# A change to a kernel

A Trainium2 kernel in raw Bass. Each change is traced through the code before it is run; then its result is given, and at the end why.

## The inputs

From the reference program:

~~~python
kernel_name = 'mk_prb_d2_jaxref_r8_4517a7'
~~~

The reference program's inputs, by name, type and shape:

~~~text
L0_attn_h: float32 [16, 256, 128]
L0_attn_Wqvk: float32 [128, 384]
L0_attn_Wo: float32 [128, 128]
L0_ffn_router_w: float32 [8, 128]
L0_ffn_router_b: float32 [8]
L0_ffn_W: float32 [8, 128, 256]
L0_ffn_V: float32 [8, 128, 256]
L0_ffn_W_out: float32 [8, 256, 128]
L1_attn_Wq: float32 [8, 16, 16]
L1_attn_Wk: float32 [8, 16, 16]
L1_attn_Wv: float32 [8, 16, 16]
L1_attn_W1: float32 [128, 128]
L1_attn_W2: float32 [128, 128]
L1_attn_gn_w: float32 [128]
L1_attn_gn_b: float32 [128]
L1_ffn_Wr: float32 [128, 8]
L1_ffn_br: float32 [8]
L1_ffn_W1: float32 [8, 128, 512]
L1_ffn_b1: float32 [8, 512]
L1_ffn_W2: float32 [8, 512, 128]
L1_ffn_b2: float32 [8, 128]
~~~

## The kernel

This version passes the check below. Parts that the changes do not touch are left out, as marked.

~~~python
from contextlib import ExitStack
import concourse.bass as bass
from concourse import mybir
F32 = mybir.dt.float32
F32R = mybir.dt.float32r
BF16 = mybir.dt.bfloat16
U32 = mybir.dt.uint32
ALU = mybir.AluOpType
ACT = mybir.ActivationFunctionType
AX = mybir.AxisListType
ds = bass.ds
P = 128
B, S, D = 16, 256, 128
N = B * S
NT = N // P
TB = S // P
EPS = 1e-5
H0, HD0 = 16, 8
H1, HD1 = 8, 16
E = 8
FH0 = 256
CAP = 256
# ... lines 23 to 29 stand in the diff
TOP_P = 0.8
NEG = -1e30
# ... lines 32 to 40 stand in the diff
BLK = 512
NB = N // BLK
TPB = BLK // P
ARRIVE = (0, 2, 4, 10, B)
# ... lines 45 to 47 left out
def build(nc, a, out):
    ctx = ExitStack()
    with ctx:
        def sb(name, shape, dt=F32, where=ctx):
            return where.enter_context(nc.sbuf_tensor(name, shape, dt))
        def sem(name):
            return ctx.enter_context(nc.semaphore(name))
# ... lines 55 to 63 left out
        ident_h = sb("ident_h", [P, P], BF16)
        mask_qk = sb("mask_qk", [P, P], BF16)
        mask_kq = sb("mask_kq", [P, P], BF16)
        before = sb("before", [P, P], BF16)
# ... lines 68 to 81 left out
        eps = sb("eps", [P, 1])
# ... lines 83 to 89 stand in the diff
        v_all = sb("v_all", [P, NT, H0 + 1, HD0], where=era)
        logits0 = sb("logits0", [P, NT, E], where=era)
# ... lines 92 to 94 left out
        rb0 = sb("rb0", [P, E], where=era)
        w_o = sb("w_o", [P, D], where=era)
        zero = sb("zero", [P, 512], where=era)
        places = sb("places", [P, P + 2 * NT + 1], where=era)
# ... lines 99 to 106 left out
        ones_t = sb("ones_t", [P, NT], where=era)
# ... lines 108 to 113 stand in the diff
        y_sb = xg
# ... lines 115 to 121 left out
        m8 = sb("m8", [P, 2, GH, TB], where=era)
        m_neg = sb("m_neg", [2 * GH, 4, P], BF16, where=era)
        q_st = sb("q_st", [P, PAIRS, 2 * GH, S], BF16, where=era)
        k_st = sb("k_st", [P, PAIRS, 2 * GH, S], BF16, where=era)
# ... lines 126 to 133 left out
        with ExitStack() as part:
            stats1 = sb("stats1", [P, NT, 6], where=part)
# ... lines 136 to 143 stand in the diff
        gT = sb("gT", [P, 2 * P], where=era)
# ... lines 145 to 182 left out
        ps = ctx.enter_context(nc.psum_tensor("ps", [P, 8, 512], F32))
# ... lines 184 to 199 left out
        v_put = sem("v_put")
# ... lines 201 to 208 stand in the diff
        v_here = sem("v_here")
        rden_done = sem("rden_done")
        wvn_done, wo_mm, at_put, x_attn, x1_done = (sem(n) for n in ("wvn_done", "wo_mm", "at_put", "x_attn", "x1_done"))
        out_done = sem("out_done")
        rows_marked, tiles_marked, tiles_known, slots_mm = (sem(n) for n in ("rows_marked", "tiles_marked", "tiles_known", "slots_mm"))
        expert_rows, xgt_mm, xgt_put = (sem(n) for n in ("expert_rows", "xgt_mm", "xgt_put"))
# ... lines 215 to 221 stand in the diff
        qk1_mm, qk1_scaled, qk1_hi, qk1_res, qk1_mid, qk1_lo = (
# ... lines 223 to 241 left out
        def num(g): return g[0] * RING + g[1]
        def div(g, by): return g[0] * (RING // by) + g[1] // by
# ... lines 244 to 262 stand in the diff
            return not known(g) or num(g) >= n
# ... lines 264 to 267 left out
        def within(g, total):
            return not known(g) or num(g) < total
# ... lines 270 to 272 left out
        def known_block(j): return j if isinstance(j, int) else None
# ... lines 274 to 280 left out
        def run_sequences(eng, step, peel=0):
# ... lines 282 to 302 left out
        TAIL0 = 4
        TAIL1 = 7
        SUMS = 5
        PARTS = 8
# ... lines 307 to 310 left out
        def ps_s(c): return ps[:, c, :]
        def ps_st(c): return ps[:, 3 + c, :]
        def ahead_of_all(g): return known(g) and num(g) == 1
        ps_o = ps[:, 6, 0:S]
# ... lines 315 to 321 stand in the diff
        def _(sp):
            for c, part_in in enumerate(x_in):
                tiles = slice(ARRIVE[c] * TB, ARRIVE[c + 1] * TB)
                sp.dma_start(x[:, tiles, :], a["h"][:, tiles, :]).then_inc(part_in, 16)
# ... lines 326 to 378 left out
            def clear(c):
                rows = y_tok.rearrange("(p r) d -> p (r d)", p=P).rearrange("p (c n k) -> p c n k", c=CLEARS, k=512)
                sp.dma_start(rows[:, c], zero[:, :].unsqueeze(1).broadcast_to([P, 2 * N * D // P // CLEARS // 512, 512])).then_inc(cleared, 16)
            def bring_experts(k, brought):
                sp.wait_ge(y_out, SLOTS // P * 16)
# ... lines 384 to 390 stand in the diff
                    load_expert(0, num(g) - 2)
                    load_expert(1, num(g) - 2)
                if known(g) and num(g) == E + 2:
# ... lines 394 to 409 stand in the diff
            def load_first(e):
                sp.dma_start(w1_first[:, :], a["w1_first"][:, ds(e, 1), :].rearrange("p o f -> p (o f)")).then_inc(first_in, 16)
# ... lines 412 to 444 left out
            for b in range(B - 4, B):
                keep_parts1(b, b % 4)
                for n, after in ((2, B - 4), (3, B - 1)):
                    if b == after:
                        sp.wait_ge(qk1_stored[n], 32)
# ... lines 450 to 456 stand in the diff
                    load_sequence(div(far, 2), at(far, RING) // 2, stack1_in[at(far, RING) // 2])
# ... lines 458 to 501 left out
        def _(pool):
# ... lines 503 to 523 left out
            def put_values(b, u):
                for t in range(TB):
                    last = nc.gpsimd.tensor_copy(v_ring[:, u, t, :, 0:HD0],
                                                 v_all[:, ds(b * TB + t, 1), 0:H0, :].rearrange("p o h d -> p (o h) d"))
                last.then_inc(v_here, 1)
# ... lines 529 to 540 stand in the diff
                                            in_offset=bass.IndirectOffsetOnAxis(ap=tok_in[:, c:c + 1], axis=0)).then_inc(expert_rows, 16)
            def give_back(e):
                pool.wait_ge(y_put, e + 1)
# ... lines 544 to 563 stand in the diff
# ... lines 564 to 617 left out
            def add_expert(j, e):
                pool.wait_ge(yv, j * E + e + 1)
                if e:
                    if e > 1:
                        pool.wait_ge(summed, j * (E - 1) + e - 1)
                    nc.gpsimd.tensor_tensor(acc[:, :], acc[:, :], yt[:, e % 2, :], ALU.add).then_inc(summed, 1)
# ... lines 624 to 633 left out
        def _(act):
# ... lines 635 to 668 left out
            def negate_max(g):
                act.wait_ge(mtr_done, num(g) + 1)
                if past(g, 4):
                    act.wait_ge(mrow_in[at(g, 4)], div(g, 4) * 16)
                nc.scalar.activation(m_neg[:, at(g, 4), :], ps_m, ACT.Copy, scale=-1.0).then_inc(mneg_done, 1)
            def evacuate(g):
# ... lines 675 to 677 left out
                nc.scalar.activation(o_ring[:, at(g, 2), :], ps_o, ACT.Copy).then_inc(o_evac, 1)
            def put_heads0(b, u):
                act.wait_ge(wv_mm, b + 1)
                if not isinstance(b, int) or b >= 2:
                    act.wait_ge(wo_mm, b - 1)
                nc.scalar.activation(wvn[:, u, :], ps_wv, ACT.Copy).then_inc(wvn_done, 1)
            wait_kept(act, 1)
# ... lines 685 to 704 stand in the diff
                for c in range(SLOTS // 512):
                    act.wait_ge(xgt_mm, c + 1)
                    nc.scalar.activation(xgT[:, c * 512:(c + 1) * 512], ps[:, c, :], ACT.Copy).then_inc(xgt_put, 1)
# ... lines 708 to 715 left out
# ... lines 716 to 724 stand in the diff
# ... lines 725 to 784 left out
            def evacuate1(g):
                act.wait_ge(pv1_done, num(g) + 1)
                if past(g, 2):
                    act.wait_ge(turned1, num(g) - 1)
# ... lines 789 to 795 stand in the diff
                b = due(g, 5)
                if b is not None:
# ... lines 798 to 841 left out
        def _(dve):
# ... lines 843 to 899 left out
            def then(instruction):
                step[0] += 1
                instruction.then_inc(routed, 1)
                dve.wait_ge(routed, step[0])
# ... lines 904 to 910 stand in the diff
                    then(nc.vector.scalar_tensor_tensor(out=left, in0=picked[:, 0, :, :], scalar=-3e38, in1=logits0[:, :, :],
                                                        op0=ALU.mult, op1=ALU.add))
                best = r_s[:, 2 + c, 0, :]
                then(nc.vector.tensor_reduce(best, left, AX.X, ALU.max))
                then(nc.vector.tensor_tensor(r_a[:, 0, :, :], left, best.unsqueeze(2).broadcast_to(by_expert), ALU.is_equal))
            def pick_first(c):
                then(nc.vector.tensor_tensor(r_a[:, 1, :, :], r_a[:, 0, :, :], rank_e[:, 1, :].unsqueeze(1).broadcast_to(by_expert), ALU.mult))
                then(nc.vector.tensor_reduce(r_s[:, 4, 0, :], r_a[:, 1, :, :], AX.X, ALU.max))
                last = nc.vector.tensor_tensor(picked[:, c, :, :], r_a[:, 1, :, :], r_s[:, 4, 0, :].unsqueeze(2).broadcast_to(by_expert), ALU.is_equal)
                then(last)
                if c:
                    nc.vector.tensor_tensor(chosen[:, :, :], picked[:, 0, :, :], picked[:, 1, :, :], ALU.add).then_inc(counted, 1)
                    nc.vector.tensor_tensor(r_s[:, 0, 0, :], r_s[:, 3, 0, :], r_s[:, 2, 0, :], ALU.subtract).then_inc(pick_d, 1)
# ... lines 924 to 929 left out
            place, expert, row, tile_of, second = (r_s[:, k, :, :] for k in (3, 4, 5, 6, 7))
# ... lines 931 to 942 left out
            def index_in():
                nc.vector.tensor_reduce(place, r_a[:, :, :, :], AX.X, ALU.add)
                then(nc.vector.tensor_reduce(expert, r_b[:, :, :, :], AX.X, ALU.add))
# ... lines 946 to 951 stand in the diff
                some = slice(n * 2 * NT // MARKS, (n + 1) * 2 * NT // MARKS)
                shape = [P, 2 * NT // MARKS, P]
                nc.vector.tensor_tensor(of_row[:, some, :], row.rearrange("p c t -> p (c t)")[:, some].unsqueeze(2).broadcast_to(shape),
                                        places[:, 0:P].unsqueeze(1).broadcast_to(shape), ALU.is_equal).then_inc(rows_marked, 1)
            def index_out():
                dve.wait_ge(slots_mm, 1)
                whole, empty, beyond, less = (tok[:, k, :] for k in range(4))
                then(nc.vector.tensor_copy(less, ps_slots[:, ST:2 * ST]))
                then(nc.vector.scalar_tensor_tensor(out=whole, in0=less, scalar=float(P), in1=ps_slots[:, 0:ST], op0=ALU.mult, op1=ALU.add))
                nc.vector.tensor_scalar(empty, whole, 0.5, NOWHERE, ALU.is_lt, ALU.mult)
# ... lines 962 to 973 stand in the diff
                then(nc.vector.scalar_tensor_tensor(out=w_v, in0=rb1_s[:, 0:H1].unsqueeze(2).broadcast_to([P, H1, HD1]), scalar=-1.0 / HD1,
                                                    in1=w_v, op0=ALU.mult, op1=ALU.add))
            def split_layer1(parts, src):
                hi, lo = parts
                then(nc.vector.tensor_copy(r32(hi[:, :]), src))
                nc.vector.tensor_tensor(r32(lo[:, :]), src, hi[:, :], ALU.subtract).then_inc(consts_ready, 1)
            def row_max(g):
# ... lines 981 to 1046 stand in the diff
                dve.wait_ge(o_turned, num(g) + 1)
                if k == 0 and past(g, 8):
                    dve.wait_ge(wv_mm, div(g, GPB0) - 1)
                heads = ps_tok.rearrange("p (t h r) -> p t h r", t=TB, h=GH)
                nc.vector.reciprocal(rden[:, at(g, 2), :, :], heads[:, :, :, HD0]).then_inc(inverted, 1)
                dve.wait_ge(inverted, num(g) + 1)
                nc.vector.tensor_tensor(wv_tok[:, u, :, k * GH * HD0:(k + 1) * GH * HD0].rearrange("p t (h d) -> p t h d", h=GH),
# ... lines 1054 to 1082 stand in the diff
                        dve.wait_ge(gated, e)
                    nc.vector.tensor_tensor(act_t[:, :, :].rearrange("p c t -> p (c t)"), ps[:, 2 + e % 2, :],
                                            act_s[:, :, :].rearrange("p c t -> p (c t)"), ALU.mult).then_inc(gate_s, 1)
# ... lines 1086 to 1088 left out
                    nc.vector.tensor_tensor(act_g[:, e % 2, :, :].rearrange("p c t -> p (c t)"), ps[:, e % 2, :],
                                            act_t[:, :, :].rearrange("p c t -> p (c t)"), ALU.mult).then_inc(gated, 1)
                    if e == 2:
                        centre_values()
                    if e == 3:
# ... lines 1094 to 1100 stand in the diff
                dve.wait_ge(rstd_ready, 2 * B + 2 * n - 1)
                nc.vector.scalar_tensor_tensor(out=shift[:, tiles], in0=moments[:, tiles, 0], scalar=-1.0, in1=rstd[:, tiles],
                                               op0=ALU.mult, op1=ALU.mult).then_inc(rstd_ready, 1)
# ... lines 1104 to 1129 left out
                    shift_of(2, LATE)
# ... lines 1131 to 1137 stand in the diff
                    if past(g, 2):
                        dve.wait_ge(pv1_done, num(g) - 1)
                    nc.vector.tensor_tensor(sc[:, u, 0:2, :].rearrange("p c (h t) -> p (c h) t", h=GH),
                                            ps[:, 3 * u:3 * u + 2, :].rearrange("p c (h t) -> p (c h) t", h=GH),
                                            upto[:, :].unsqueeze(1).broadcast_to([P, 2 * GH, P]), ALU.mult).then_inc(masked, 1)
# ... lines 1143 to 1257 left out
        def _(pe):
# ... lines 1259 to 1280 left out
            pe.wait_ge(consts_ready, 5)
# ... lines 1282 to 1303 stand in the diff
                last.then_inc(s_done, 1)
            def turn_max(g):
# ... lines 1306 to 1317 stand in the diff
                qs, ks = (st[0:R0 + 1, r // 2, (r % 2) * GH:(r % 2) * GH + GH, :] for st in (q_st, k_st))
                if past(g, 1):
# ... lines 1320 to 1341 stand in the diff
                    pe.wait_ge(o_evac, num(g))
                    pe.wait_ge(wv_put, num(g))
                for h in range(GH):
# ... lines 1345 to 1350 stand in the diff
                                            start=False, stop=True, skip_group_check=True)
# ... lines 1352 to 1393 stand in the diff
                last.then_inc(slots_mm, 1)
            def turn_out(g):
                pe.wait_ge(o_evac, num(g) + 1)
                for t in range(TB):
                    last = nc.tensor.transpose(ps_tok[:, t * P:(t + 1) * P], o_ring[:, at(g, 2), t * P:(t + 1) * P], ident[:, :])
                last.then_inc(o_turned, 1)
# ... lines 1400 to 1411 left out
            def middle():
# ... lines 1413 to 1440 left out
                for e in range(E):
                    if e + 1 < E:
# ... lines 1443 to 1449 stand in the diff
                pe.wait_ge(xl_put, b + 1)
# ... lines 1451 to 1522 left out
            def hidden(j, m):
# ... lines 1524 to 1530 left out
                if known_block(j) != 0 or m >= 4:
# ... lines 1532 to 1538 stand in the diff
# ... lines 1539 to 1623 left out
    at = np.arange(P)
# ... lines 1625 to 1668 left out
~~~

## The check

Each version is built for the chip and then run in the instruction-level simulator with its race detector on. The run must end, and the outputs must be finite and agree with the reference within bounds. A version can fail by a data race, a semaphore race, a deadlock, NaN or inf, wrong values, a read of memory that it has not written, or a refusal by the build. The simulator fills memory that was never written with NaN and refuses most reads of bytes that still belong to an earlier tile. The race detector takes semaphore waits and drains, with what follows from them, as order. Queue order serves between TensorE's matmuls and transposes, except in the row-tile case below; on another engine it does not order a compute instruction's write after an earlier compute instruction's read, whatever the distance. It also counts as data races, when nothing orders them, two engines on one PSUM bank and 32-partition quadrant, reads included; two matmuls from different row tiles of one tiling mode into one bank and quadrant; and two Pool instructions in which different Q7 cores both read or both write the same 16 partitions, the cores being counted from each operand's start partition. A wait on an engine's compute instruction covers its earlier compute instructions. Most reads of SBUF or PSUM bytes last written under another tensor's name are refused, padding included.

## Change 1, to the kernel above

~~~diff
--- before.py
+++ after.py
@@ -23,7 +23,7 @@
 SLOTS = E * CAP
 ST = SLOTS // P
 NOWHERE = 2e6
-MARKS = 8
+MARKS = 16
 CLEARS = 8
 FH1 = 512
 FC = FH1 // P
@@ -32,9 +32,15 @@
 GH = 4
 G0 = B * H0 // GH
 G1 = B * H1 // GH
-MIDDLE = 3
+MIDDLE = 4
 GPB0 = H0 // GH
 RING = 8
+COUNT = 4
+MARK = 10
+FIND = 20
+COLLECTS = 24
+GIVES = MIDDLE * RING
+BRING = GIVES + RING
 PAIRS = RING // 2
 R0 = 9 * HD0
 R1 = 8 * HD1
@@ -83,7 +89,6 @@
         warm = sb("warm", [P, 1])
         rb1_s = sb("rb1_s", [P, H1])
         gates = sb("gates", [P, NT, E])
-        pick_p = sb("pick_p", [P, 2, NT])
         era = ExitStack()
         w1_raw = sb("w1_raw", [P, 2 * P + PROJ1], where=era)
         y_top = sb("y_top", [P, NT, D], where=era)
@@ -108,6 +113,10 @@
         tok_in = sb("tok_in", [P, ST], U32, where=era)
         tok_out = sb("tok_out", [P, ST], U32, where=era)
         tok = sb("tok", [P, 4, ST], where=era)
+        pick_p = sb("pick_p", [P, 2, NT], where=era)
+        r_rest = sb("r_rest", [P, 2 * NT], where=era)
+        p_parts = sb("p_parts", [P, 3, 2 * NT], BF16, where=era)
+        p_slot = sb("p_slot", [P, ST], where=era)
         y_more = sb("y_more", [P, NT, D], where=era)
         xg = y_more[:, 0:ST, :]
         xgT = y_more[:, ST:NT, :].rearrange("p t c -> p (t c)")
@@ -136,8 +145,8 @@
             o_ring = sb("o_ring", [P, 2, S], where=part)
             probs = sb("probs", [P, 2, 3, 512], where=part)
             in_tile = sb("in_tile", [P, 2 * NT, ST], BF16, where=part)
-            of_tile = sb("of_tile", [P, 2 * NT, 2, ST], BF16, where=part)
-            of_row = sb("of_row", [P, 2 * NT, P], BF16, where=part)
+            of_tile = sb("of_tile", [P, 2 * NT, 5, ST], BF16, where=part)
+            of_row = y_top.rearrange("p t d -> p (t d)").bitcast(BF16).rearrange("p (n r) -> p n r", r=P)
         era.close()
         era = ExitStack()
         x_hl = sb("x_hl", [P, 2, N], where=era)
@@ -201,8 +210,10 @@
         ones_row = sem("ones_row")
         qk_stored = [sem(f"qk_stored{v}") for v in range(4)]
         stack_in = [sem(f"stack_in{r}") for r in range(PAIRS)]
+        early_done, early_max = sem("early_done"), sem("early_max")
         s_done, max_done, mtr_done, mneg_done = sem("s_done"), sem("max_done"), sem("mtr_done"), sem("mneg_done")
         mrow_in = [sem(f"mrow_in{r}") for r in range(4)]
+        early_cut, late_cut = sem("early_cut"), sem("late_cut")
         st_done, exp_done, pv_done, o_evac = sem("st_done"), sem("exp_done"), sem("pv_done"), sem("o_evac")
         o_turned, wv_put, wv_mm = sem("o_turned"), sem("wv_put"), sem("wv_mm")
         inverted = sem("inverted")
@@ -215,7 +226,7 @@
         up_mm, sig_done, gate_s, gated, down_mm, y_put = (sem(n) for n in ("up_mm", "sig_done", "gate_s", "gated", "down_mm", "y_put"))
         routed, counted, indexed, pick_d, pick_e = (sem(n) for n in ("routed", "counted", "indexed", "pick_d", "pick_e"))
         gathered = [sem(f"gathered{u}") for u in range(2)]
-        cleared, y_out, last_rows = sem("cleared"), sem("y_out"), sem("last_rows")
+        cleared, y_out = sem("cleared"), sem("y_out")
         x1_half = sem("x1_half")
         xh_put, xl_put = sem("xh_put"), sem("xl_put")
         p1_mm = sem("p1_mm")
@@ -244,19 +255,27 @@
         def plus(g, k): return g[0], g[1] + k
         def at(g, size): return g[1] % size
         def known(g): return isinstance(g[0], int)
-        def run_slots(eng, total, slot, middle=None, peel=1, tail=0):
-            for n in range(peel * RING):
+        def run_groups(slot, middle=None, tail=0):
+            for n in range(G0 + tail):
+                if n == MIDDLE * RING and middle is not None:
+                    middle()
                 slot((0, n))
-            last = total // RING - 1
-            stretches = [(peel, last)] if middle is None else [(peel, MIDDLE), (MIDDLE, MIDDLE + 1), (MIDDLE + 1, last)]
-            for k, (first, end) in enumerate(stretches):
-                if k == 1:
-                    middle()
-                with eng.Fori(first, end) as i:
-                    for r in range(RING):
-                        slot((i, r), late=k == 2)
+        def run_slots(eng, total, slot, tail=0):
+            for n in range(RING):
+                slot((0, n))
+            with eng.Fori(1, total // RING - 1) as i:
+                for r in range(RING):
+                    slot((i, r))
             for n in range(total - RING, total + tail):
-                slot((0, n), late=True)
+                slot((0, n))
+        def pair_added(b):
+            return BRING + 2 + b if b != 12 else 4 * b + 8
+        def pair_counted(b):
+            return BRING + 4 + b if b < 12 else 4 * b + 10 - 2 * (b > 12) if b < B - 1 else 4 * b + 7
+        def by_table(g):
+            return known(g) and COLLECTS <= num(g) < GIVES + RING
+        def cut(g):
+            return num(g) + 1 - (0 if known(g) and num(g) < COLLECTS else GIVES + RING - COLLECTS)
         def half_ring(g, after):
             return (g[1] - after) // 2 % 2
         def past(g, n):
@@ -315,7 +334,7 @@
         ps_tok = ps[:, 6, S:2 * S]
         ps_wv = ps[:, 7, P:P + S]
         ps_m = ps[0:2 * GH, 7, 0:P]
-        ps_slots = ps[:, 7, P + S:P + S + 2 * ST]
+        ps_slots = ps[:, 7, P + S:P + S + 5 * ST]
         def ps_count(n): return ps[:, 6 + n, S:2 * S]
         qk_rows = qk_parts.rearrange("b c i (d a h) t -> b c (i d) a (h t)", d=HD0, a=2)
         @block.sync
@@ -384,7 +403,7 @@
                 for c, y in enumerate((y_top, y_more)):
                     sp.dma_start(y[:, ds(k * (NT // 8), NT // 8), :],
                                  y_tok[ds(k * (N // 8) + c * N, N // 8)].rearrange("(t p) d -> p t d", p=P)).then_inc(brought, 16)
-            def slot(g, late=False):
+            def slot(g):
                 if within(plus(g, 2), G0):
                     move_max(plus(g, 2))
                 if known(g) and 0 <= num(g) - 2 < E:
@@ -394,16 +413,15 @@
                     sp.wait_ge(zeroed, 5)
                 if known(g) and 0 <= num(g) - E - 2 < CLEARS:
                     clear(num(g) - E - 2)
-                if late and not known(g) and g[1] % GPB0 == 0:
-                    bring_experts(div(plus(g, -(MIDDLE + 1) * RING), GPB0), gathered[g[1] // GPB0 % 2])
-                if known(g) and num(g) in (G0 - RING, G0 - RING + 2):
-                    bring_experts((num(g) - (G0 - RING)) // 2 + 6, last_rows)
+                if 0 <= num(g) - BRING < 16 and num(g) % 2 == 0:
+                    k = (num(g) - BRING) // 2
+                    bring_experts(k, gathered[k % 2])
                 if g[1] % 2 == 1 and within(plus(g, 7), G0):
                     far = plus(g, 7)
                     sp.wait_ge(st_done, num(g) + 1)
                     load_pair(div(far, GPB0), at(far, GPB0) // 2, at(far, RING) // 2)
-            run_slots(sp, G0, slot, lambda: None, peel=2)
-            sp.wait_ge(x1_done, 2)
+            run_groups(slot)
+            sp.wait_ge(x1_done, 8)
             sp.dma_start(gam[:, :, :], a["gam"]).then_inc(late_in, 16)
             def load_raw(name, e, u):
                 sp.dma_start(w_raw[:, u, :], a[name][:, ds(e, 1), :].rearrange("p o f -> p (o f)")).then_inc(raw_in[u], 16)
@@ -450,7 +468,7 @@
                         load_sequence(n, n, stack1_in[n])
             for v in range(4):
                 sp.wait_ge(qk1_stored[v], 16 * (B // 4 + 1))
-            def slot(g, late=False):
+            def slot(g):
                 if g[1] % 2 == 1 and within(plus(g, 7), G1):
                     far = plus(g, 7)
                     sp.wait_ge(s1_done, num(g) + 1)
@@ -529,12 +547,21 @@
             pool.wait_ge(v_put, B + CREDIT)
             for u in range(2):
                 put_values(u, u)
-            def mark_tiles():
+            def mark_tiles(n):
                 pool.wait_ge(tiles_marked, 1)
-                nc.gpsimd.tensor_tensor(of_tile[:, :, 0, :], in_tile[:, :, :],
-                                        places[:, P + 2 * NT:].unsqueeze(2).broadcast_to([P, 2 * NT, ST]), ALU.mult).then_inc(tiles_known, 1)
-                nc.gpsimd.tensor_tensor(of_tile[:, :, 1, :], in_tile[:, :, :],
-                                        places[:, P:P + 2 * NT].unsqueeze(2).broadcast_to([P, 2 * NT, ST]), ALU.mult).then_inc(tiles_known, 1)
+                some = slice(n % 2 * NT, n % 2 * NT + NT)
+                what = (places[:, P + 2 * NT:].broadcast_to([P, NT]), places[:, P + some.start:P + some.stop],
+                        p_parts[:, 0, some], p_parts[:, 1, some], p_parts[:, 2, some])[n // 2]
+                nc.gpsimd.tensor_tensor(of_tile[:, some, n // 2, :], in_tile[:, some, :], what.unsqueeze(2).broadcast_to([P, NT, ST]), ALU.mult)\
+                  .then_inc(tiles_known, 1)
+            def add_experts(b):
+                pool.wait_ge(gathered[b // 2 % 2], b // 4 * 32 + 32)
+                if b <= 12:
+                    pool.wait_ge(x_attn, b + 1)
+                tiles = x[:, b * TB:(b + 1) * TB, :]
+                for c, y in enumerate((y_top, y_more)):
+                    pool.wait_ge(x1_half, b * 2 + c)
+                    nc.gpsimd.tensor_tensor(tiles, tiles, y[:, b * TB:(b + 1) * TB, :], ALU.add).then_inc(x1_half, 1)
             def collect(first, end):
                 for c in range(first, end):
                     pool.indirect_dma_start(out=xg[:, c, :], out_offset=None, in_=x_rows,
@@ -544,20 +571,32 @@
                 for c in range(2 * e, 2 * e + 2):
                     pool.indirect_dma_start(out=y_tok, out_offset=bass.IndirectOffsetOnAxis(ap=tok_out[:, c:c + 1], axis=0),
                                             in_=y_sb[:, c, :], in_offset=None, bounds_check=2 * N - 1, oob_is_err=False).then_inc(y_out, 16)
-            for b in range(B - 2):
-                pool.wait_ge(pv_done, (b + 1) * GPB0)
-                put_values(b + 2, b % 2)
-                if b == 0:
-                    mark_tiles()
-                if b == 2:
+            def cut_off(tiles, done):
+                nc.gpsimd.affine_select(tiles, tiles, pattern=[[0, GH], [1, P]], compare_op=ALU.is_ge, fill=0.0, base=0, channel_multiplier=-1)\
+                  .then_inc(done, 1)
+            def slot(g):
+                if within(g, G0) and not by_table(g):
+                    pool.wait_ge(exp_done, num(g) + 1)
+                    cut_off(probs[:, at(g, 2), 1:3, :].rearrange("p c (h k) -> p (c h) k", h=2)[:, :, 0:P], early_cut)
+                    cut_off(probs[:, at(g, 2), 0, :].rearrange("p (h k) -> p h k", h=GH), late_cut)
+                if g[1] % GPB0 == 1 and past(g, GPB0 + 1) and within(plus(g, GPB0 - 1), G0):
+                    pool.wait_ge(pv_done, num(g) - 1)
+                    put_values(div(plus(g, GPB0 - 1), GPB0), (g[1] // GPB0 + 1) % 2)
+                if 0 <= num(g) - MARK < 10:
+                    mark_tiles(num(g) - MARK)
+                if known(g) and num(g) == COLLECTS:
                     pool.wait_ge(indexed, 1)
                     wait_kept(pool, 1)
-                if b in (2, 3):
-                    collect((b - 2) * ST // 2, (b - 1) * ST // 2)
-                if b == MIDDLE * RING // GPB0 - 1:
+                if known(g) and COLLECTS <= num(g) < COLLECTS + ST // 2:
+                    collect(2 * (num(g) - COLLECTS), 2 * (num(g) - COLLECTS) + 2)
+                if known(g) and num(g) == GIVES:
                     pool.wait_ge(cleared, CLEARS * 16)
-                    for e in range(E):
-                        give_back(e)
+                if known(g) and GIVES <= num(g) < GIVES + E:
+                    give_back(num(g) - GIVES)
+                for b in range(B):
+                    if pair_added(b) == num(g):
+                        add_experts(b)
+            run_groups(slot, tail=TAIL0)
             def low1(b, v):
                 pool.wait_ge(qk1_mid, b + 1)
                 nc.gpsimd.tensor_tensor(qk1_p[:, v, :, 2, :], qk1_rest[:, v % 2, :, :], qk1_p[:, v, :, 1, :], ALU.subtract).then_inc(qk1_lo, 1)
@@ -685,20 +724,20 @@
             act.wait_ge(qk_lo, B + CREDIT)
             for n in range(2):
                 negate_max((0, n))
-            def slot(g, late=False):
-                if within(plus(g, 2), G0):
-                    negate_max(plus(g, 2))
+            def slot(g):
+                if g[1] % GPB0 == 2 and past(g, 6):
+                    put_heads0(div(plus(g, -6), GPB0), 1 - g[1] // GPB0 % 2)
                 if within(g, G0):
                     act.wait_ge(st_done, num(g) + 1)
                     if past(g, 2):
                         act.wait_ge(pv_done, num(g) - 1)
                     nc.scalar.activation(probs[:, at(g, 2), :, :], ps[:, 3:6, :], ACT.Exp, scale=float(D) ** -0.5)\
                       .then_inc(exp_done, 1)
-                if g[1] % GPB0 == 2 and past(g, 6):
-                    put_heads0(div(plus(g, -6), GPB0), 1 - g[1] // GPB0 % 2)
+                if within(plus(g, 2), G0):
+                    negate_max(plus(g, 2))
                 if past(g, 1) and within(plus(g, -1), G0):
                     evacuate(plus(g, -1))
-                if known(g) and num(g) == 1:
+                if num(g) == COUNT + 1:
                     act.wait_ge(pick_d, 1)
                     nc.scalar.activation(r_s[:, 1, 0, :], r_s[:, 0, 0, :], ACT.Exp).then_inc(pick_e, 1)
             def middle():
@@ -716,9 +755,10 @@
                 put_down(E - 1)
             def put_down(e):
                 act.wait_ge(down_mm, e + 1)
-                nc.scalar.activation(y_sb[:, 2 * e:2 * e + 2, :].rearrange("p c d -> p (c d)"), ps[:, 4 + e % 2, 0:2 * D], ACT.Copy)\
-                  .then_inc(y_put, 1)
-            run_slots(act, G0, slot, middle, peel=2, tail=TAIL0)
+                for c in range(2 * e, 2 * e + 2):
+                    last = nc.scalar.activation(y_sb[:, c, :], ps[:, 4 + e % 2, (c - 2 * e) * D:(c - 2 * e + 1) * D], ACT.Copy, scale=p_slot[:, c:c + 1])
+                last.then_inc(y_put, 1)
+            run_groups(slot, middle, TAIL0)
             def deviation1(n, tiles):
                 act.wait_ge(var_ready, n)
                 nc.scalar.activation(std[:, tiles], var[:, tiles], ACT.Sqrt).then_inc(std_ready, 1)
@@ -789,7 +829,7 @@
                 nc.scalar.activation(o1_ring[:, at(g, 2), :], ps_o1, ACT.Copy).then_inc(o1_evac, 1)
             act.wait_ge(lg1_put, B + CREDIT)
             act.wait_ge(late_in, 11 * 16)
-            def slot(g, late=False):
+            def slot(g):
                 u = at(g, 2)
                 if known(g) and num(g) == 1:
                     act.wait_ge(qk1_lo, B + CREDIT)
@@ -904,7 +944,8 @@
             by_expert = [P, NT, E]
             dve.wait_ge(v_put, B + CREDIT)
             dve.wait_ge(w_in, 5 * 16)
-            then(nc.vector.tensor_tensor(logits0[:, :, :], v_all[:, :, H0, :], rb0[:, :].unsqueeze(1).broadcast_to(by_expert), ALU.add))
+            def add_router_bias():
+                then(nc.vector.tensor_tensor(logits0[:, :, :], v_all[:, :, H0, :], rb0[:, :].unsqueeze(1).broadcast_to(by_expert), ALU.add))
             def mark_best(c):
                 left = r_b[:, 0, :, :] if c else logits0[:, :, :]
                 if c:
@@ -946,6 +987,7 @@
                 then(nc.vector.tensor_scalar(second, place, P - 0.5, None, ALU.is_gt))
                 nc.vector.scalar_tensor_tensor(out=row, in0=second, scalar=float(-P), in1=place, op0=ALU.mult, op1=ALU.add)
                 then(nc.vector.scalar_tensor_tensor(out=tile_of, in0=expert, scalar=float(CAP // P), in1=second, op0=ALU.mult, op1=ALU.add))
+            def mark_tiles():
                 nc.vector.tensor_tensor(in_tile[:, :, :], tile_of.rearrange("p c t -> p (c t)").unsqueeze(2).broadcast_to([P, 2 * NT, ST]),
                                         places[:, 0:ST].unsqueeze(1).broadcast_to([P, 2 * NT, ST]), ALU.is_equal).then_inc(tiles_marked, 1)
             def mark_rows(n):
@@ -962,12 +1004,20 @@
                 then(nc.vector.tensor_scalar(beyond, whole, N + 0.5, float(N), ALU.is_gt, ALU.mult))
                 nc.vector.scalar_tensor_tensor(out=tok_out[:, :], in0=whole, scalar=-1.0, in1=empty, op0=ALU.add, op1=ALU.add)
                 then(nc.vector.scalar_tensor_tensor(out=less, in0=whole, scalar=-1.0, in1=beyond, op0=ALU.add, op1=ALU.subtract))
-                nc.vector.tensor_scalar(tok_in[:, :], less, 0.0, None, ALU.max).then_inc(indexed, 1)
+                then(nc.vector.tensor_scalar(tok_in[:, :], less, 0.0, None, ALU.max))
+                then(nc.vector.tensor_copy(p_slot[:, :], ps_slots[:, 2 * ST:3 * ST]))
+                then(nc.vector.tensor_tensor(p_slot[:, :], p_slot[:, :], ps_slots[:, 3 * ST:4 * ST], ALU.add))
+                nc.vector.tensor_tensor(p_slot[:, :], p_slot[:, :], ps_slots[:, 4 * ST:5 * ST], ALU.add).then_inc(indexed, 1)
             def weigh_experts():
                 dve.wait_ge(pick_e, 1)
                 then(nc.vector.tensor_scalar(r_s[:, 2, 0, :], r_s[:, 1, 0, :], 1.0, None, ALU.add))
                 then(nc.vector.reciprocal(pick_p[:, 0, :], r_s[:, 2, 0, :]))
                 then(nc.vector.tensor_tensor(pick_p[:, 1, :], r_s[:, 1, 0, :], pick_p[:, 0, :], ALU.mult))
+                whole, rest = pick_p.rearrange("p c t -> p (c t)"), r_rest[:, :]
+                then(nc.vector.tensor_copy(p_parts[:, 0, :], whole))
+                then(nc.vector.tensor_tensor(rest, whole, p_parts[:, 0, :], ALU.subtract))
+                then(nc.vector.tensor_copy(p_parts[:, 1, :], rest))
+                then(nc.vector.tensor_tensor(p_parts[:, 2, :], rest, p_parts[:, 1, :], ALU.subtract))
             def centre_values():
                 w_v = w1_raw[:, 2 * P:3 * P].rearrange("p (h d) -> p h d", h=H1)
                 then(nc.vector.tensor_reduce(rb1_s[:, 0:H1], w_v, AX.X, ALU.add))
@@ -981,66 +1031,71 @@
                 row_max_first(g)
                 row_max_second(g)
             def row_max_first(g):
-                dve.wait_ge(s_done, num(g) + 1)
+                dve.wait_ge(early_done, num(g) + 1)
                 if past(g, 2):
                     dve.wait_ge(mtr_done, num(g) - 1)
                 first = 3 if ahead_of_all(g) else 0
-                nc.vector.tensor_reduce(m8[:, at(g, 2), :, 0], ps[:, first, :].rearrange("p (h k) -> p h k", h=GH), AX.X, ALU.max)
+                nc.vector.tensor_reduce(m8[:, at(g, 2), :, 0], ps[:, first, :].rearrange("p (h k) -> p h k", h=GH), AX.X, ALU.max).then_inc(early_max, 1)
             def row_max_second(g):
+                dve.wait_ge(s_done, num(g) + 1)
                 first = 3 if ahead_of_all(g) else 0
                 nc.vector.tensor_reduce(m8[:, at(g, 2), :, 1], ps[:, first + 1:first + 3, :].rearrange("p c (h k) -> p (c h) k", h=2),
                                         AX.X, ALU.max).then_inc(max_done, 1)
-            mark_best(0)
-            pick_first(0)
             row_max((0, 0))
             row_max((0, 1))
-            row_max((0, 2))
-            mark_best(1)
+            row_max_first((0, 2))
             def variance_of(tiles):
-                dve.wait_ge(x1_done, tiles.stop // (NT // 8))
+                dve.wait_ge(x1_done, tiles.stop)
                 for t in range(tiles.start, tiles.stop):
                     nc.vector.bn_aggr(moments[:, t, :], stats1[:, t, :]).then_inc(moments_done, 1)
                 dve.wait_ge(moments_done, NT + tiles.stop)
                 nc.vector.tensor_scalar(var[:, tiles], moments[:, tiles, 1], EPS, None, ALU.add).then_inc(var_ready, 1)
-            def slot(g, late=False):
-                if known(g) and num(g) == 1:
+            def stats_of(b):
+                dve.wait_ge(x1_half, (b + 1) * 2)
+                dve.wait_ge(x_attn, b + 1)
+                for t in range(b * TB, (b + 1) * TB):
+                    nc.vector.bn_stats(stats1[:, t, :], x[:, t, :]).then_inc(x1_done, 1)
+            def slot(g):
+                n = num(g)
+                if within(plus(g, 2), G0) and n != MIDDLE * RING:
+                    row_max_second(plus(g, 2))
+                if n == COUNT:
                     take_counts()
+                if n == FIND + 1:
+                    index_out()
+                if n % GPB0 == 3 and n >= 7:
+                    add_attention(div(plus(g, -7), GPB0))
+                if n >= 2 and within(plus(g, -2), G0):
+                    divide(plus(g, -2))
                 if within(plus(g, 3), G0):
                     row_max_first(plus(g, 3))
-                if past(g, 2) and within(plus(g, -2), G0):
-                    divide(plus(g, -2))
-                if within(plus(g, 3), G0):
-                    row_max_second(plus(g, 3))
-                if known(g) and num(g) == 0:
+                if n == 0:
+                    add_router_bias()
+                    mark_best(0)
+                if n == 1:
+                    pick_first(0)
+                if n == 2:
+                    mark_best(1)
+                if n == 3:
                     pick_first(1)
-                if known(g) and num(g) == 3:
+                if n == COUNT + 1:
                     count_ahead()
+                if n == COUNT + 2:
                     pick_places()
-                if known(g) and num(g) == 4:
+                if n == COUNT + 3:
                     index_in()
-                if known(g) and num(g) == 10:
+                if n == COUNT + 4:
+                    mark_tiles()
                     weigh_experts()
-                if known(g) and num(g) == 13:
-                    index_out()
-                if known(g) and 0 <= num(g) - 5 < MARKS:
-                    mark_rows(num(g) - 5)
-                if g[1] % GPB0 == 3 and past(g, 7):
-                    add_attention(div(plus(g, -7), GPB0))
-                if late and not known(g) and g[1] % GPB0 >= 2:
-                    add_expert(div(plus(g, -(MIDDLE + 1) * RING), GPB0), g[1] // GPB0 % 2, g[1] % GPB0 - 2)
-                if late and not known(g) and g[1] % GPB0 == 3:
-                    stats_of(div(plus(g, -(MIDDLE + 1) * RING), GPB0))
-                if known(g) and num(g) in (G0 - 4, G0 - 3):
-                    add_expert(6, 0, num(g) - (G0 - 4))
-                if known(g) and num(g) == G0 - 3:
-                    stats_of(6)
-                if known(g) and num(g) == G0 - 2:
+                for m in range(MARKS):
+                    if MARK - 1 + m * (FIND - MARK + 1) // MARKS == n:
+                        mark_rows(m)
+                for b in range(B):
+                    if pair_counted(b) == n:
+                        stats_of(b)
+                if n == G0 - 4:
                     variance_of(EARLY)
-                if known(g) and num(g) in (G0, G0 + 1):
-                    add_expert(7, 1, num(g) - G0)
-                if known(g) and num(g) == G0 + 3:
-                    dve.wait_ge(x_attn, B)
-                    stats_of(7)
+                if n == G0 + 3:
                     variance_of(LATE)
             def divide(g):
                 k, u = at(g, GPB0), at(g, RING) // GPB0
@@ -1054,29 +1109,12 @@
                                         heads[:, :, :, 0:HD0], rden[:, at(g, 2), :, :].unsqueeze(3).broadcast_to([P, TB, GH, HD0]), ALU.mult).then_inc(wv_put, 1)
             def add_attention(b):
                 dve.wait_ge(wo_mm, b + 1)
-                if known_block(b) == B - 1:
-                    dve.wait_ge(x1_half, 2 * NT)
+                if b > 12:
+                    dve.wait_ge(x1_half, (b + 1) * 2)
                 tiles = x[:, ds(b * TB, TB), :]
                 nc.vector.tensor_tensor(tiles, tiles, ps_wv.rearrange("p (t c) -> p t c", t=TB), ALU.add).then_inc(x_attn, 1)
-            def add_expert(k, u, c):
-                if c == 0:
-                    dve.wait_ge(x_attn, B - 1 if known_block(k) == 7 else k * 2 + 2)
-                    if isinstance(k, int):
-                        dve.wait_ge(last_rows, 4 * 16)
-                    else:
-                        dve.wait_ge(gathered[u], (k - u) * 16 + 32)
-                for v in range(NT // 8):
-                    tile = ds(k * (NT // 8) + v, 1)
-                    row = x[:, tile, :].rearrange("p o c -> p (o c)")
-                    nc.vector.scalar_tensor_tensor(out=row, in0=(y_top, y_more)[c][:, tile, :].rearrange("p o c -> p (o c)"),
-                                                   scalar=pick_p[:, c, tile], in1=row, op0=ALU.mult, op1=ALU.add).then_inc(x1_half, 1)
-                dve.wait_ge(x1_half, k * (NT // 4) + (c + 1) * (NT // 8))
-            def stats_of(k):
-                for v in range(NT // 8):
-                    tile = ds(k * (NT // 8) + v, 1)
-                    last = nc.vector.bn_stats(stats1[:, tile, :].rearrange("p o c -> p (o c)"), x[:, tile, :].rearrange("p o c -> p (o c)"))
-                last.then_inc(x1_done, 1)
             def middle():
+                row_max_second((0, MIDDLE * RING + 2))
                 for e in range(E):
                     dve.wait_ge(sig_done, e + 1)
                     if e >= 1:
@@ -1094,7 +1132,7 @@
                         split_layer1(w1_qk, w1_raw[:, 0:2 * P])
                     if e == 4:
                         split_layer1(w1_p, w1_raw[:, 2 * P:])
-            run_slots(dve, G0, slot, middle, peel=2, tail=TAIL0)
+            run_groups(slot, middle, TAIL0)
             def shift_of(n, tiles):
                 dve.wait_ge(std_ready, B + n)
                 nc.vector.reciprocal(rstd[:, tiles], std[:, tiles]).then_inc(rstd_ready, 1)
@@ -1131,7 +1169,7 @@
             run_sequences(dve, step1, peel=4)
             rest1(B - 1, 3)
             dve.wait_ge(qk1_res, B + CREDIT)
-            def slot(g, late=False):
+            def slot(g):
                 u = at(g, 2)
                 if within(g, G1):
                     dve.wait_ge(s1_done, num(g) + 1)
@@ -1282,22 +1320,31 @@
             pe.wait_ge(qk_res, B + CREDIT)
             pe.wait_ge(v_put, B + CREDIT)
             pe.wait_ge(ones_row, 16)
-            def scores(g):
+            def stacks(g):
                 r = at(g, RING)
-                qs, ks = (st[:, r // 2, (r % 2) * GH:(r % 2) * GH + GH, :] for st in (q_st, k_st))
-                if r % 2 == 0:
-                    pe.wait_ge(stack_in[r // 2], div(g, RING) * 64 + 64)
+                return (st[:, r // 2, (r % 2) * GH:(r % 2) * GH + GH, :] for st in (q_st, k_st))
+            def before_it(g): return 1 if known(g) and num(g) == 2 else num(g)
+            def scores_early(g):
+                if at(g, RING) % 2 == 0:
+                    pe.wait_ge(stack_in[at(g, RING) // 2], div(g, RING) * 64 + 64)
+                dst = (ps_st if ahead_of_all(g) else ps_s)(0)
+                if past(g, 2):
+                    pe.wait_ge(early_max, before_it(g))
+                nc.tensor.matmul(dst.rearrange("p (h k) -> p h k", h=GH), ident_h[:, :],
+                                 mask_qk[:, :].unsqueeze(1).broadcast_to([P, GH, P]), start=True, stop=False, skip_group_check=True)
+                qs, ks = stacks(g)
+                for h in range(GH):
+                    last = nc.tensor.matmul(dst[:, h * P:(h + 1) * P], qs[0:R0, h, 0:P], ks[0:R0, h, 0:P],
+                                            start=False, stop=True, skip_group_check=True)
+                last.then_inc(early_done, 1)
+            def scores_late(g):
                 dst = ps_st if ahead_of_all(g) else ps_s
                 if past(g, 2):
-                    pe.wait_ge(max_done, 1 if known(g) and num(g) == 2 else num(g))
-                nc.tensor.matmul(dst(0).rearrange("p (h k) -> p h k", h=GH), ident_h[:, :],
-                                 mask_qk[:, :].unsqueeze(1).broadcast_to([P, GH, P]), start=True, stop=False, skip_group_check=True)
+                    pe.wait_ge(max_done, before_it(g))
                 for c in (1, 2):
                     nc.tensor.matmul(dst(c).rearrange("p (h k) -> p h k", h=2)[:, :, P:S], ident_h[:, :],
                                      mask_qk[:, :].unsqueeze(1).broadcast_to([P, 2, P]), start=True, stop=False, skip_group_check=True)
-                for h in range(GH):
-                    nc.tensor.matmul(dst(0)[:, h * P:(h + 1) * P], qs[0:R0, h, 0:P], ks[0:R0, h, 0:P],
-                                     start=False, stop=True, skip_group_check=True)
+                qs, ks = stacks(g)
                 for h in range(GH):
                     last = nc.tensor.matmul(dst(1 + h // 2)[:, h % 2 * S:(h % 2 + 1) * S], qs[0:R0, h, P:S], ks[0:R0, h, :],
                                             start=False, stop=True, skip_group_check=True)
@@ -1306,12 +1353,12 @@
                 pe.wait_ge(max_done, num(g) + 1)
                 if past(g, 1):
                     pe.wait_ge(mneg_done, num(g))
+                if g[1] % GPB0 == 0 and past(g, 8):
+                    pe.wait_ge(wvn_done, div(plus(g, -8), GPB0) + 1)
+                if num(g) == FIND + 3:
+                    pe.wait_ge(indexed, 1)
                 if g[1] % GPB0 == 1 and past(g, 9):
-                    pe.wait_ge(wvn_done, div(plus(g, -9), GPB0) + 1)
-                if known(g) and num(g) == 16:
-                    pe.wait_ge(indexed, 1)
-                if g[1] % GPB0 == 2 and past(g, 10):
-                    pe.wait_ge(x_attn, div(plus(g, -10), GPB0) + 1)
+                    pe.wait_ge(x_attn, div(plus(g, -9), GPB0) + 1)
                 nc.tensor.transpose(ps_m, m8[:, at(g, 2), :, :].rearrange("p h t -> p (h t)"), ident[:, :]).then_inc(mtr_done, 1)
             def scores_t(g):
                 r = at(g, RING)
@@ -1320,22 +1367,26 @@
                     pe.wait_ge(exp_done, num(g))
                 else:
                     pe.wait_ge(max_done, 2)
-                nc.tensor.matmul(ps_st(0).rearrange("p (h k) -> p h k", h=GH), ident_h[:, :],
-                                 mask_kq[:, :].unsqueeze(1).broadcast_to([P, GH, P]), start=True, stop=False, skip_group_check=True)
-                for c in (1, 2):
-                    nc.tensor.matmul(ps_st(c).rearrange("p (h k) -> p h k", h=2)[:, :, 0:P], ident_h[:, :],
-                                     mask_kq[:, :].unsqueeze(1).broadcast_to([P, 2, P]), start=True, stop=False, skip_group_check=True)
+                if by_table(g):
+                    nc.tensor.matmul(ps_st(0).rearrange("p (h k) -> p h k", h=GH), ident_h[:, :],
+                                     mask_kq[:, :].unsqueeze(1).broadcast_to([P, GH, P]), start=True, stop=False, skip_group_check=True)
+                    for c in (1, 2):
+                        nc.tensor.matmul(ps_st(c).rearrange("p (h k) -> p h k", h=2)[:, :, 0:P], ident_h[:, :],
+                                         mask_kq[:, :].unsqueeze(1).broadcast_to([P, 2, P]), start=True, stop=False, skip_group_check=True)
                 pe.wait_ge(mrow_in[r % 4], div(g, 4) * 16 + 16)
                 for h in range(GH):
                     nc.tensor.matmul(ps_st(0)[:, h * P:(h + 1) * P], ks[:, h, P:S], qs[:, h, P:S],
-                                     start=False, stop=True, skip_group_check=True)
+                                     start=not by_table(g), stop=True, skip_group_check=True)
                 for h in range(GH):
                     last = nc.tensor.matmul(ps_st(1 + h // 2)[:, h % 2 * S:(h % 2 + 1) * S], ks[:, h, 0:P], qs[:, h, :],
-                                            start=False, stop=True, skip_group_check=True)
+                                            start=not by_table(g), stop=True, skip_group_check=True)
                 last.then_inc(st_done, 1)
             def weigh(g):
                 k, u = at(g, GPB0), at(g, RING) // GPB0
-                pe.wait_ge(exp_done, num(g) + 1)
+                if by_table(g):
+                    pe.wait_ge(exp_done, num(g) + 1)
+                else:
+                    pe.wait_ge(early_cut, cut(g))
                 if k == 0:
                     pe.wait_ge(v_here, div(g, GPB0) + 1)
                 if past(g, 1):
@@ -1345,6 +1396,8 @@
                     nc.tensor.matmul(ps_o[32 * h:32 * h + 2 * HD0, :], v_ring[:, u, 0, k * GH + h, :],
                                      probs[:, at(g, 2), 1 + h // 2, h % 2 * S:(h % 2 + 1) * S],
                                      start=True, stop=False, skip_group_check=True)
+                if not by_table(g):
+                    pe.wait_ge(late_cut, cut(g))
                 for h in range(GH):
                     last = nc.tensor.matmul(ps_o[32 * h:32 * h + 2 * HD0, P:S], v_ring[:, u, 1, k * GH + h, :],
                                             probs[:, at(g, 2), 0, h * P:(h + 1) * P],
@@ -1352,42 +1405,46 @@
                 last.then_inc(pv_done, 1)
             def count():
                 pe.wait_ge(counted, 1)
-                pe.wait_ge(mneg_done, 3)
+                pe.wait_ge(mneg_done, COUNT + 2)
+                pe.wait_ge(o_evac, COUNT - 1)
                 for n, lhs in enumerate((before, ones_h)):
                     last = nc.tensor.matmul(ps_count(n), lhs[:, :], chosen[:, :, :].rearrange("p t e -> p (t e)"), start=True, stop=True)
                 last.then_inc(counted, 1)
             for n in range(3):
-                scores((0, n))
+                scores_early((0, n))
+                scores_late((0, n))
                 if n:
                     turn_max((0, n - 1))
-            def slot(g, late=False):
-                if known(g) and num(g) == 1:
+            def slot(g):
+                if within(plus(g, 3), G0):
+                    scores_early(plus(g, 3))
+                if num(g) == COUNT:
                     count()
-                if within(plus(g, 3), G0):
-                    scores(plus(g, 3))
-                if known(g) and num(g) == 1:
-                    pe.wait_ge(counted, 3)
-                if past(g, 2) and within(plus(g, -2), G0):
-                    turn_out(plus(g, -2))
-                if within(plus(g, 2), G0):
-                    turn_max(plus(g, 2))
-                if within(g, G0):
-                    scores_t(g)
                 k, u = g[1] % GPB0, 1 - g[1] // GPB0 % 2
-                if k >= 2 and within(plus(g, 2), G0):
-                    pe.wait_ge(mneg_done, num(g) + 3)
-                if known(g) and num(g) == 13:
-                    pe.wait_ge(mneg_done, num(g) + 3)
-                    find_slots()
+                if k >= 2 and past(g, 6):
+                    pe.wait_ge(mneg_done, num(g) + 2 if within(plus(g, 1), G0) else G0)
                 if k == 2 and past(g, 6):
                     turn_heads(div(plus(g, -6), GPB0), u)
                 if k == 3 and past(g, 7):
                     attention_out(div(plus(g, -7), GPB0), u)
+                if within(g, G0):
+                    scores_t(g)
+                if num(g) == COUNT:
+                    pe.wait_ge(counted, 3)
+                if past(g, 2) and within(plus(g, -2), G0):
+                    turn_out(plus(g, -2))
+                if within(plus(g, 3), G0):
+                    scores_late(plus(g, 3))
+                if within(plus(g, 2), G0):
+                    turn_max(plus(g, 2))
+                if num(g) == FIND:
+                    pe.wait_ge(mneg_done, num(g) + 3)
+                    find_slots()
                 if past(g, 1) and within(plus(g, -1), G0):
                     weigh(plus(g, -1))
             def find_slots():
                 pe.wait_ge(rows_marked, MARKS)
-                pe.wait_ge(tiles_known, 2)
+                pe.wait_ge(tiles_known, 10)
                 for n in range(2 * NT):
                     last = nc.tensor.matmul(ps_slots, of_row[:, n, :], of_tile[:, n, :, :].rearrange("p u c -> p (u c)"),
                                             start=(n == 0), stop=(n == 2 * NT - 1), skip_group_check=True)
@@ -1443,7 +1500,7 @@
                         up(e + 1)
                     down(e)
                 pe.wait_ge(y_put, E)
-            run_slots(pe, G0, slot, middle, peel=2, tail=TAIL0)
+            run_groups(slot, middle, TAIL0)
             pe.wait_ge(x_attn, B)
             def transposes(b, u):
                 pe.wait_ge(xn_second, (b + 1) * TB)
@@ -1532,7 +1589,7 @@
                     pe.wait_ge(f_lo, n - 3)
                 three(ps[:, m % 4, :], [w[:, e, c * P:(c + 1) * P] for w in (w1_h, w1_l)],
                       [x_hl[:, i, ds(j * BLK, BLK)] for i in range(2)]).then_inc(h_mm, 1)
-            def slot(g, late=False):
+            def slot(g):
                 if within(g, G1):
                     scores1(g)
                 if known(g) and num(g) == G1 + 1:
~~~

### Trace

1. Hunks in order.
- Constants: MARKS 8→16, MIDDLE 3→4, so GIVES=32 and BRING=40. G0 = 16*16/4 = 64.
- SBUF: `pick_p` moves into `era`; `r_rest`, `p_parts` and `p_slot` are new. `of_tile` grows from 2 to 5 planes, and `of_row` becomes a BF16 view of `y_top`.
- Semaphores: `early_done`, `early_max`, `early_cut`, `late_cut` are new; `last_rows` goes.
- `run_groups` unrolls layer 0; `pair_added`, `pair_counted`, `by_table` and `cut` are new.
- PSUM: `ps_slots` in bank 7 widens to 5*ST.
- SP: bring at slots 40, 42, ..., 54, alternating `gathered[0]` and `gathered[1]`.
- Pool: tile marking in ten parts, `cut_off` on `probs`, collects, gives, and the expert adds.
- ACT: slot order changes; `put_down` scales by `p_slot`.
- DVE: routing steps are respread, row maxima are split, the expert adds leave, `stats_of` goes per sequence.
- PE: scores are split, the mask matmul is conditional, the bank 7 waits move.

2. Space and shapes. ST = 2048/128 = 16. `ps_slots` spans columns 384 to 464, inside the 512 of bank 7. `of_row` needs 64*128*2 = 16384 bytes, and `y_top` has 32*128*4 = 16384, so the view fits. `of_tile` grows by 6144 bytes, while 16384 bytes of separate `of_row` go away. No growth problem here.

3. Does the `of_row` view collide with gathered rows? DVE writes it in slots 9 to 20, and PE reads it in `find_slots` at slot 20. SP overwrites `y_top` only from slot 40, after `sp.wait_ge(y_out, SLOTS // P * 16)`. Each give follows `y_put` and `down_mm`, hence PE's slot 20. Ordered. Other uses of `y_top` in omitted lines cannot be judged.

4. Is bank 7 free at FIND? `find_slots` in slot 20 waits `mneg_done` 23, which covers ACT's read for group 22. DVE's read of `ps_wv` for b=3 is covered by `turn_max(21)` in slot 19, which waits `x_attn` (21-9)/4+1 = 4. ACT's heads copy for b=3 is covered by `turn_max(20)` waiting `wvn_done` 4. PE's next bank 7 write is `turn_max(23)` in slot 21, with `pe.wait_ge(indexed, 1)`. DVE's slot 21 runs `row_max_second(23)` before `index_out`, so `max_done` 24 can arrive. Neither a collision nor a cycle.

5. Do the cut counts match? Groups 0 to 23 cut once each, giving 24. Groups 24 to 39 are `by_table` and wait for `exp_done`. Group 40 waits for 41-16 = 25, the 25th cut. Group 63 waits for 48, which equals 24+24. The fill keeps k >= p, meaning query >= key, in the transposed scores. In the unmasked case each score matmul has `start=True` and stands alone, so clearing the bank's bits loses no partial sum; the Trainium skill's PSUM page says that only bits are cleared, not data.

6. Marks: `tiles_known` gets ten increments in slots 10 to 19, and PE waits for 10. `9 + m*11//16` runs from 9 to 19 for m=0..15, giving 16 increments against MARKS=16. That corrects step 3: the last mark is in slot 19. `p_parts` is written through `then` in DVE slot 8, in `weigh_experts`. It follows `tiles_marked`, but does Pool's first `p_parts` read follow it? Reads begin at part 4, in slot 14. Pool's slot 14 waits `exp_done` 15, whose scores required DVE row maxima of slots well after 8. Ordered.

7. Gathered waits. k=0 (slot 40) and k=2 (slot 44) both use `gathered[0]`, 32 per pair. Pool waits for 32 in `add_experts(0)`, slot 42, and in `add_experts(1)`, slot 43. Is SP's slot 44 held until those waits pass? Its early step `move_max(46)` is omitted; taken to need `negate_max(46)`, it follows PE's `turn_max(46)`, which follows `weigh(42)` and so `late_cut` of group 42. Pool's gathered wait comes after that cut in the same slot. No printed line orders it before the k=2 transfers. A semaphore race is therefore possible at this place, depending on omitted waits and on how the detector counts.

8. Expert-add order. The lines are:
`return BRING + 2 + b if b != 12 else 4 * b + 8`
`pool.wait_ge(x1_half, b * 2 + c)`
The conditional covers the whole sum. b=0 gives slot 42, b=1 gives 43, b=11 gives 53. b=12 gives 56. b=13 gives 55, b=14 gives 56, b=15 gives 57.
Pool walks slots in rising order, so the adds run 0..11, then 13, then 12.
For b=0, c=0 waits for 0 and increments to 1; c=1 waits for 1 and increments to 2. After b=11 the count is 24.
Slot 54 adds nothing. Slot 55 takes b=13: `gathered[0]` must reach 13//4*32+32 = 128, which four pairs (k=0,2,4,6) supply. `if b <= 12` skips `x_attn`. Then c=0 waits for `x1_half` >= 26.

9. Can anything else raise `x1_half` from 24 to 26? The printed increments are only the two in `add_experts`; the old DVE increments in `add_expert` are deleted. The count used elsewhere agrees: `stats_of(b)` waits (b+1)*2, and `add_attention` for b=13 waits 28, a total of 32 for 16 sequences. The missing two belong to b=12, which stands in Pool's slot 56 behind this wait. Pool blocks on itself.
The block spreads: DVE's slot 59 waits for 28, and PE's `weigh(56)` needs `early_cut`, which Pool's slot 56 never issues. All engines stop.

10. Remaining places. `stats_of(12)` at slot 58 and `stats_of(13)` at 60 are in rising order; only the add order is inverted. `variance_of(EARLY)` comes at slot 60, beyond the stop. `p_slot` is filled before `indexed`, and ACT reads it in `middle`, after PE's expert work that depends on the collects.

11. Weighing. The self-wait of Pool at slot 55 is certain on every schedule: 26 is wanted, 24 is reachable, and the producer is later on the same queue. The shared `gathered` semaphore in step 7 would be met earlier, but it is only possible. The forecast is a hang, with a semaphore race as the alternative.

Verdict before the run: it deadlocks (chance of passing: 3 in 100).

### Result

The version failed with a semaphore race.

~~~text
SemaphoreRace: SP (I-446) increments semaphore 184:gathered0 from 32 to 48 and is not ordered after Pool (I-1262)'s wait for it >= 32, which can be met by SP (I-422) (incremented it to 16), SP (I-423) (incremented it to 32) and also by SP (I-423) (incremented it to 32) and this update: on hardware the wait may pass after either.
~~~

## Trying a fix

Step 7 found it: I-446 is slot 44's `bring_experts(2, ...)` raising `gathered0` to 48, I-1262 Pool's wait for 32, I-422 and I-423 pair 0. SP must await the semaphore's earlier pairs before each bring. Steps 8 and 9's add order is mended too.

~~~diff
--- before.py
+++ after.py
@@ -270,5 +270,5 @@
                 slot((0, n))
         def pair_added(b):
-            return BRING + 2 + b if b != 12 else 4 * b + 8
+            return BRING + 2 + b + 2 * (b > 11)
         def pair_counted(b):
             return BRING + 4 + b if b < 12 else 4 * b + 10 - 2 * (b > 12) if b < B - 1 else 4 * b + 7
@@ -416,4 +416,5 @@
                 if 0 <= num(g) - BRING < 16 and num(g) % 2 == 0:
                     k = (num(g) - BRING) // 2
+                    sp.wait_ge(gathered[k % 2], k // 2 * 32)
                     bring_experts(k, gathered[k % 2])
                 if g[1] % 2 == 1 and within(plus(g, 7), G0):
~~~

Each later pair's increments now follow the increments that Pool's wait counts, and SP waits only for its own transfers. Adds 12 to 15 move to slots 56 to 59, in the order that `x1_half` demands; attention 13, 14 and 15 follows at DVE slots 59, 63 and 67. The new risk is a cycle near slot 56, but attention 12 needs nothing from that Pool slot. Left-out lines after layer 0 remain the larger doubt. Chance of passing: 77 in 100.

The patched version passed the check.

The pass shows that both hunks together pass the simulator's check; it was not run on a chip. The wait cures the race, giving up that pairs k-2 and k be in flight together. Neither hunk was run alone, and no run showed the slot 55 hang. "SP must await" is too strong: order after Pool's waits would also serve. "Adds 12 to 15 move" is false of b=12, already in slot 56.

## Why change 1 failed

The rule is that of a wait for at least a count: an uncounted increment that could help to meet it in place of a counted one must be ordered after the wait or after the increments that it counted. Before the change DVE itself awaited `gathered`, and its later row maxima, queued behind, likely fed SP's `move_max`, whose lines are left out. On a chip, the Trainium skill's DMA page warns, such a wait may pass before the first data has fully landed, leaving stale `y_top` or `y_more`.

The trace in hindsight. Step 7 reached the pair: "No printed line orders it before the k=2 transfers". Step 11 then called it "only possible" and put the slot 55 hang first. Step 7 had left the race to omitted waits and to how the detector counts. The checker objects to missing order itself, and the slots involved, 42 to 44, come long before 55. The cuts in Pool's `slot` stand before `add_experts(b)`, so the chain through PE stops short of the wait.

The hang of steps 8 and 9 holds by arithmetic but was not run. The patched version does not have it: `2 * (b > 11)` gives slots 56, 57, 58 and 59 for b=12 to 15.

Step 9 is slightly off on DVE, which would stop earlier, in slot 58. There `divide` of group 56 waits for `o_turned` 57, which needs the blocked `weigh(56)`, and `stats_of(12)` behind it waits for 26.

To carry over. When a wait for at least a count moves, or the order behind it changes, check that every increment that it does not count, and that could stand in for a counted one, is ordered after that very wait or after the increments that it counts, and count an earlier unordered increment of that kind as a failure ahead of a later certain hang.
